# A change to a kernel

A Trainium2 kernel in Tile. Each change is traced through the code before it is run; then its result is given, and at the end why.

## The inputs

From the reference program:

~~~python
kernel_name = 'mk_cond_seq_d2_seqx_r2_9f001e'
~~~

The reference program's inputs, by name, type and shape:

~~~text
x: float32 [8, 512, 512]
cond_1024: float32 [8, 512]
mask_BxSxSx11_ik0: int32 [8, 512, 512, 11]
L0_cond_W_self: float32 [512, 1024]
L0_cond_b_self: float32 [512]
L0_cond_w_bias: float32 [11]
L0_cond_b_bias: float32 []
L0_cond_Wq: float32 [2, 512, 512]
L0_cond_bq: float32 [2, 512]
L0_cond_Wk: float32 [2, 512, 512]
L0_cond_bk: float32 [2, 512]
L0_cond_Wout: float32 [2, 16, 32, 512]
L0_cond_bout: float32 [2, 512]
L1_cond_ln_g: float32 [512]
L1_cond_ln_b: float32 [512]
L1_cond_Wg: float32 [512, 512]
L1_cond_bg: float32 [512]
L1_cond_Wb: float32 [512, 512]
L1_cond_bb: float32 [512]
L1_cond_Wqkv: float32 [1536, 512]
L1_cond_bqkv: float32 [1536]
L1_cond_Wp: float32 [512, 512]
L1_cond_bp: float32 [512]
L1_cond_W1: float32 [2048, 512]
L1_cond_b1: float32 [2048]
L1_cond_W2: float32 [512, 2048]
L1_cond_b2: float32 [512]
~~~

## The kernel

This version passes the check below. Parts that the changes do not touch are left out, as marked.

~~~python
import math
from contextlib import ExitStack
import concourse.bass as bass
import concourse.tile as tile
from concourse import mybir
from concourse.masks import make_identity
from concourse._compat import with_exitstack
F32 = mybir.dt.float32
BF16 = mybir.dt.bfloat16
I32 = mybir.dt.int32
AF = mybir.ActivationFunctionType
ALU = mybir.AluOpType
AX = mybir.AxisListType
PSUM = bass.MemoryType.PSUM
DRAM = bass.MemoryType.DRAM
B, N, F = 8, 512, 512
P = 128
C = N // P
H = 16
DH = F // H
HG = H // 4
NG = 20
D2 = 2 * NG
HM = H * D2
KB = HM // P
L = 11
BH = B // 2
MH = BH * NG
BIG = 9000000000000000.0
EPS = 1e-05
COLS = ["bk0", "bk1", "bq0", "bq1", "b_self", "b_q", "b_k", "b_v"]
GATE_VECS = ["bg", "bb", "ln_g", "ln_b"]
ROW_BP, ROW_BOUT = 0, 1
@with_exitstack
def graph_then_self_attention(ctx: ExitStack, tc: tile.TileContext, x, x_t, near, near_t, labels, w_self_t, wq, wk_t,
                              wout_t, wg_t, wb_t, wqkv_t, wp_t, cols, gate_vecs, rows, out):
    nc = tc.nc
    def blocks(ap):
        return ap.rearrange("(c p) f -> p c f", p=P)
    const = ctx.enter_context(tc.tile_pool(name="const", bufs=1))
    dram = ctx.enter_context(tc.tile_pool(name="dram", bufs=1, space=DRAM))
    ident = const.tile([P, P], F32, name="ident")
    make_identity(nc, ident)
    nv = len(COLS) * C
    vec = const.tile([P, nv + C * DH + L + 1], F32, name="vec")
# ... lines 46 to 48 left out
    minus_half = const.tile([P, C], F32, name="minus_half")
    nc.vector.memset(minus_half, -0.5)
    gates_t = const.tile([P, 2, C, B], F32, name="gates_t")
    gates = dram.tile([B, 2, F], F32, name="gates")
    mid = dram.tile([B, N, F], F32, name="mid")
    q_d = dram.tile([B, HM], F32, name="q_d")
    vo_d = dram.tile([B, 2, NG, F], F32, name="vo_d")
    wring = ctx.enter_context(tc.tile_pool(name="wring", bufs=4))
    xp = ctx.enter_context(tc.tile_pool(name="xp", bufs=3))
    turned = ctx.enter_context(tc.tile_pool(name="turned", bufs=2))
    feat = ctx.enter_context(tc.tile_pool(name="feat", bufs=1))
    kv = ctx.enter_context(tc.tile_pool(name="kv", bufs=2))
    qk0 = ctx.enter_context(tc.tile_pool(name="qk0", bufs=1))
    small = ctx.enter_context(tc.tile_pool(name="small", bufs=4))
    att_scale = 1.0 / math.sqrt(F)
    W1 = []
    def weight(name, src):
        t = wring.tile([P, C, F], F32, tag="w", name=name)
        nc.sync.dma_start(t, blocks(src))
        return t
    XQ, Z, HT, Q, K, V, AO, GATE, STATS, PAIRS = {}, {}, {}, {}, {}, {}, {}, {}, {}, {}
    def statistics(src, name):
        st = small.tile([P, 6], F32, tag="st", name=f"st_{name}")
        nc.vector.bn_stats(st, src)
        mv = small.tile([P, 2], F32, tag="mv", name=f"mv_{name}")
        nc.vector.bn_aggr(mv, st)
        nc.vector.tensor_scalar(mv[:, 1:2], mv[:, 1:2], EPS, None, ALU.add)
        nc.gpsimd.tensor_tensor(mv[:, 1:2], mv[:, 1:2], minus_half[:, 0:1], ALU.pow)
        STATS[name] = mv
    def fetch(b):
        XQ[b] = xp.tile([P, C, F], F32, tag="x", name=f"xq_{b}")
        nc.sync.dma_start(XQ[b], blocks(mid[b]))
    def norm_stats(b, c, src=None):
        statistics((src or XQ[b])[:, c, :], f"{b}_{c}")
    def norm(b, c, src=None):
        if c == 0:
            Z[b] = turned.tile([P, C, F], F32, tag="turned", name=f"z_{b}")
        mv = STATS[f"{b}_{c}"]
        nc.vector.tensor_scalar(Z[b][:, c, :], (src or XQ[b])[:, c, :], mv[:, 0:1], mv[:, 1:2], ALU.subtract, ALU.mult)
    def bias(b, c):
        nc.gpsimd.tensor_tensor(XQ[b][:, c, :], XQ[b][:, c, :], bp_bc, ALU.add)
    def turn(b, f):
        if f == 0:
            pool = turned if b == 1 else feat
            HT[b] = pool.tile([P, C, N], F32, tag="turned" if b == 1 else "feat", name=f"ht_{b}")
        pz = bank(f"pz_{b}_{f}")
        for c in range(C):
            nc.tensor.transpose(pz[:, c * P:(c + 1) * P], Z[b][:, c, f * P:(f + 1) * P], ident)
        factor, term = (gates_t[:, i, f, b:b + 1] for i in range(2))
        nc.scalar.activation(HT[b][:, f, :], pz, AF.Identity, bias=term, scale=factor)
    class Group:
        def __init__(self, name, stationary, moving, after):
            self.name, self.stationary, self.moving, self.after = name, stationary, moving, after
        def half(self, n):
            if n == 0:
                self.out = bank(self.name)
            for k in (2 * n, 2 * n + 1):
                nc.tensor.matmul(self.out, self.stationary(k), self.moving(k), start=(k == 0), stop=(k == C - 1))
            if n == 1:
                self.after(self.out)
    def q_or_k(i, f):
        def after(out):
            if f == 0:
                dst = qk0.tile([P, N], F32, tag="qk"[i], name=f"{'qk'[i]}_0_0")
            else:
                if f < 3:
                    PAIRS[i, 0, f // 2] = qkp.tile([P, 2, N], F32, tag="qk"[i], name=f"{'qk'[i]}_0_pair_{f // 2}")
# ... lines 116 to 119 left out
            else:
                nc.vector.tensor_scalar(dst, out, b_col, None, ALU.add)
            (Q, K)[i][0, f] = dst
        return Group(f"pqk_0_{i}_{f}", lambda k: W1[i][:, k, f * P:(f + 1) * P], lambda k: HT[0][:, k, :], after)
    def value(c):
        def after(out):
            if c == 0:
                V[0] = kv.tile([P, C, HM], F32, tag="kv", name="v_0")[:, :, 0:F]
            nc.scalar.copy(V[0][:, c, :], out)
        return Group(f"pv1_0_{c}", lambda k: HT[0][:, k, c * P:(c + 1) * P], lambda k: W1[2][:, k, :], after)
    M = F // 2
    def quarter(t, p, q):
        return t[:, 2 * p:2 * p + 2, M * q:M * (q + 1)]
    with ExitStack() as l0:
        w0 = l0.enter_context(tc.tile_pool(name="w0", bufs=1))
        two = l0.enter_context(tc.tile_pool(name="two", bufs=2))
        three = l0.enter_context(tc.tile_pool(name="three", bufs=3))
        pro = l0.enter_context(tc.tile_pool(name="pro", bufs=1))
        feat01 = l0.enter_context(tc.tile_pool(name="feat01", bufs=1))
        ps = l0.enter_context(tc.tile_pool(name="ps0", bufs=4, space=PSUM))
        ps_p = l0.enter_context(tc.tile_pool(name="ps_p", bufs=2, space=PSUM))
        l0.enter_context(tc.manual_schedule())
        def bank(name):
            return ps.tile([P, 512], F32, tag="bank", name=name)
        def pair(name):
            return ps_p.tile([P, 2, 512], F32, tag="pair", name=name)
        vtk = three.tile([P, C, 2 * MH], F32, tag="t", name="vtk")
        ws = w0.tile([P, C, F], F32, name="ws")
# ... lines 148 to 151 left out
        zeros = two.tile([P, N], F32, tag="live", name="zeros")[:, 0:2 * P]
# ... lines 153 to 156 left out
        WO = [xp.tile([P, C, F], F32, tag="x", name="wo_0"), feat.tile([P, C, F], F32, tag="feat", name="wo_1")]
        X = {}
        def load_x(b):
            X[b] = xp.tile([P, C, F], F32, tag="x", name=f"x_{b}")
            nc.sync.dma_start(X[b], blocks(x[b]))
        VT, LIVE, SF, QR = {}, {}, {}, {}
        def load_vt(b):
            VT[b] = turned.tile([P, C, N], F32, tag="turned", name=f"vt_{b}")
            for cut in (slice(0, 2), slice(2, C)) if b == 0 else (slice(0, C),):
                nc.sync.dma_start(VT[b][:, cut], blocks(x_t[b])[:, cut])
        load_vt(0)
        wc = weight("wc", w_self_t[F:2 * F, :])
        x_kv = wring.tile([MH, 2, F], F32, tag="w", name="x_kv")
        nc.sync.dma_start(x_kv, near.rearrange("i m f -> m i f"))
        load_x(0)
        def room(name):
            return w0.tile([P, 3 * C * HM], F32, tag="kq3", name=name)
        WK = {}
        for d in range(2):
            WK[d] = weight(f"wk{d}", wk_t[d])
        gate_vec = pro.tile([P, len(GATE_VECS), P], F32, name="gate_vec")
        head = pro.tile([P, 4], F32, name="head")
# ... lines 179 to 181 left out
        MASK, ADD, LABELS = {}, {}, {}
        nothing = pro.tile([P, 1], F32, name="nothing")
        nc.vector.memset(nothing, 0.0)
        def load_labels(b, halves=(0, 1)):
            for i in halves:
                LABELS[b, i] = two.tile([P, 2, D2 * L], I32, tag="labels", name=f"labels_{b}_{i}")
                nc.sync.dma_start(LABELS[b, i], labels[b, i * N // 2:(i + 1) * N // 2, :].rearrange("(c p) m -> p c m", p=P))
        def edges(b, c, halves=(0, 1)):
            if c == 0 and 0 in halves:
                MASK[b] = two.tile([P, C, D2], F32, tag="mask", name=f"mask_{b}")
                ADD[b] = two.tile([P, C, D2], F32, tag="add", name=f"add_{b}")
            src = LABELS[b, c // 2][:, c % 2, :].rearrange("p (m l) -> p m l", l=L)
            weighted = src.bitcast(F32)
            total = two.tile([P, D2], F32, tag="total", name=f"total_{b}_{c}_{halves[0]}")
            if 0 in halves:
                nc.vector.tensor_reduce(total, src, AX.X, ALU.add)
                nc.vector.tensor_tensor(MASK[b][:, c, :], total, nothing.to_broadcast([P, D2]), ALU.is_gt)
            if 1 not in halves:
                return
            nc.vector.tensor_tensor(weighted, src, edge_bc[:, None, 0:L].to_broadcast([P, D2, L]), ALU.mult)
            nc.vector.tensor_reduce(total, weighted, AX.X, ALU.add)
            nc.vector.tensor_tensor(ADD[b][:, c, :], total, edge_bc[:, L:L + 1].to_broadcast([P, D2]), ALU.add)
        def far_away(b):
            far = two.tile([P, C, D2], F32, tag="far", bufs=1, name=f"far_{b}")
            nc.vector.tensor_scalar(far, MASK[b], 1.0, BIG, ALU.subtract, ALU.mult)
            nc.vector.tensor_tensor(ADD[b], ADD[b], far, ALU.add)
        vo = w0.tile([P, 2, KB, P], F32, name="vo")
        nc.gpsimd.memset(vo, 0.0)
        def by_cond(out, w):
            for k in range(C):
                for j in range(4):
                    nc.tensor.matmul(out[DH * j:DH * (j + 1), :], cond_sb[:, k, :], w[:, k, j * P:(j + 1) * P],
                                     start=(k == 0), stop=(k == C - 1))
        def to_columns(src):
            return src.rearrange("p (j r) -> p j r", j=4)[:, :, 0:B]
        LT = {}
        def live_sums(b):
            sums = two.tile([P, C], F32, tag="sums", name=f"sums_{b}")
            for c in range(C):
                nc.scalar.activation(X[b][:, c, :], X[b][:, c, :], AF.Copy, accum_out=sums[:, c:c + 1])
            LT[b] = two.tile([P, C], F32, tag="lt", name=f"lt_{b}")
            nc.vector.tensor_scalar(LT[b], sums, 0.0, None, ALU.not_equal)
        def live_of(b):
            pl = bank(f"pl_{b}") if b else pair("pl_0")[:, 0, :]
            for c in range(C):
                nc.tensor.transpose(pl[:, c * P:(c + 1) * P], LT[b][:, c:c + 1].to_broadcast([P, P]), ident)
            LIVE[b] = two.tile([P, N], F32, tag="live", name=f"live_{b}")
            nc.scalar.copy(LIVE[b], pl)
        def self_feat_main(b, blocks_of_f):
            if 0 in blocks_of_f:
                pool, tag = (feat, "feat") if b % 3 == 2 else (feat01, f"feat{b % 3}")
                SF[b] = pool.tile([P, C, N], F32, tag=tag, name=f"sf_{b}")
            psf = {f: bank(f"psf_{b}_{f}") for f in blocks_of_f}
            for k in range(C):
                for f in blocks_of_f:
                    nc.tensor.matmul(psf[f], ws[:, k, f * P:(f + 1) * P], VT[b][:, k, :], start=(k == 0), stop=(k == C - 1))
            return psf
        def self_feat_rest(b, psf):
            for f in psf:
                o = SF[b][:, f, :]
                nc.scalar.activation(o, LIVE[b], AF.Identity, bias=col["b_self"][:, f:f + 1], scale=cond_c[:, f, b:b + 1])
                nc.vector.tensor_tensor(o, psf[f], o, ALU.add)
        def self_feat(b, blocks_of_f):
            self_feat_rest(b, self_feat_main(b, blocks_of_f))
        parts = l0.enter_context(tc.tile_pool(name="parts", bufs=1))
        SA, TB, Y0, TO_ADD0 = {}, {}, {}, []
        def a0(p, q):
            return quarter(ws, q, p)
        def weight_sums0(n):
            SA[n] = a0(1, 0) if n == 2 else parts.tile([P, 2, M], F32, name=f"s{n + 1}_self")
            x0, x1, how = ((a0(1, 0), a0(1, 1), ALU.add), (SA.get(0), a0(0, 0), ALU.subtract),
                           (a0(0, 0), a0(1, 0), ALU.subtract), (a0(0, 1), SA.get(1), ALU.subtract))[n]
            nc.vector.tensor_tensor(SA[n], x0, x1, how)
        def turned_sums(b, n):
            B11, B12, B21, B22 = (quarter(VT[b], p, q) for p in range(2) for q in range(2))
            TB[n] = {0: B12, 3: B21}.get(n) or parts.tile([P, 2, M], F32, tag=f"t{n}", name=f"ts{n + 1}_{b}")
            x0, x1 = ((B12, B11), (B22, TB.get(0)), (B22, B12), (B21, TB.get(1)))[n]
            nc.gpsimd.tensor_tensor(TB[n], x0, x1, ALU.subtract)
        def self_feat_product(b, n):
            if n == 1:
                pool, tag = (feat, "feat") if b % 3 == 2 else (feat01, f"feat{b % 3}")
                SF[b] = pool.tile([P, C, N], F32, tag=tag, name=f"sf_{b}")
            a = {1: lambda: a0(0, 0), 2: lambda: a0(0, 1), 3: lambda: SA[3], 4: lambda: a0(1, 1), 5: lambda: SA[0],
                 6: lambda: SA[1], 7: lambda: SA[2]}[n]()
            t = {1: lambda: quarter(VT[b], 0, 0), 2: lambda: quarter(VT[b], 1, 0), 3: lambda: quarter(VT[b], 1, 1),
                 4: lambda: TB[3], 5: lambda: TB[0], 6: lambda: TB[1], 7: lambda: TB[2]}[n]()
            o = bank(f"psf_{b}_p{n}").rearrange("p (m n) -> p m n", m=2)
            for m in range(2):
                for k in range(2):
                    nc.tensor.matmul(o[:, m, :], a[:, k, m * P:(m + 1) * P], t[:, k, :], start=(k == 0), stop=(k == 1))
            if n in (1, 6, 7):
                less = Y0.get(b)
                Y0[b] = parts.tile([P, 2, M], F32, tag="y", bufs=2, name=f"ys{n}_{b}")
                if n == 1:
                    nc.scalar.copy(Y0[b], o)
                    for f in range(C):
                        nc.scalar.activation(SF[b][:, f, :], LIVE[b], AF.Identity, bias=col["b_self"][:, f:f + 1],
                                             scale=cond_c[:, f, b:b + 1])
                else:
                    nc.vector.tensor_tensor(Y0[b], o, less, ALU.add)
                for p, q in {1: ((0, 0),), 6: ((0, 1),), 7: ((1, 0), (1, 1))}[n]:
                    TO_ADD0.append((quarter(SF[b], p, q), Y0[b]))
            for p, q in {2: ((0, 0),), 3: ((0, 1),), 4: ((1, 0),), 5: ((1, 1), (0, 1))}.get(n, ()):
                nc.vector.tensor_tensor(quarter(SF[b], p, q), o, quarter(SF[b], p, q), ALU.add)
        def q_row(b):
            QR[b] = two.tile([P, HM], F32, tag="q_row", name=f"q_row_{b}")
            nc.sync.dma_start(QR[b], q_d[b].partition_broadcast(P))
        sums_kv = pro.tile([MH, 2], F32, name="sums_kv")
        sfk = pro.tile([P, C, 2 * MH], F32, name="sfk")
        psk = [pair(f"psk_{i}") for i in range(2)]
        for k in range(C):
            for f in range(C):
                o = psk[f // 2][:, f % 2, :2 * MH]
                nc.tensor.matmul(o, ws[:, k, f * P:(f + 1) * P], vtk[:, k, :], start=(k == 0), stop=(k == C - 1))
        load_labels(0)
        BOUT = []
        for d in range(2):
            nc.sync.dma_start(WO[d], blocks(wout_t[d]))
            t = (three if d else two).tile([P, KB, P], F32, tag="t" if d else "wt", name=f"bout_{d}")
            BOUT.append(t.rearrange("p i n -> p (i n)")[:MH, :F])
            nc.sync.dma_start(BOUT[d], rows[ROW_BOUT + d].partition_broadcast(MH))
        scale = 1.0 / math.sqrt(DH)
        bks = pro.tile([P, 2, HG], F32, name="bks")
        bqh = pro.tile([P, 2, HG, 4], F32, name="bqh")
        for d in range(2):
            nc.vector.tensor_scalar(bks[:, d, :], col[f"bk{d}"], scale, None, ALU.mult)
            for g in range(HG):
                nc.vector.tensor_scalar(bqh[:, d, g, :], head, col[f"bq{d}"][:, g:g + 1], None, ALU.mult)
        first = self_feat_main(0, (0,))
        pcw = bank("pcw")
        by_cond(pcw[:, 2 * MH:2 * MH + P], wc)
        cond_r = two.tile([P, KB, P], F32, tag="wt", name="cond_r")[:, 0, :]
        nc.vector.tensor_copy(cond_r, pcw[:, 2 * MH:2 * MH + P])
        nc.vector.tensor_reduce(sums_kv, x_kv, AX.X, ALU.add)
        nc.vector.tensor_scalar(sums_kv, sums_kv, 0.0, None, ALU.not_equal)
        live_sums(0)
        WQ = {(d, 0): weight(f"wq{d}_0", wq[d]) for d in range(2)}
        nc.sync.dma_start(gate_vec, gate_vecs)
        load_x(1)
        first.update(self_feat_main(0, (1,)))
        for i in range(2):
            nc.tensor.transpose(pcw[:, i * MH:(i + 1) * MH], sums_kv[:, i:i + 1].to_broadcast([MH, P]), ident[:MH, :MH])
        nc.tensor.transpose(pcw[:, 2 * MH:2 * MH + P], cond_r, ident)
        cond_c = pro.tile([P, C, B], F32, name="cond_c")
        nc.vector.tensor_copy(cond_c, to_columns(pcw[:, 2 * MH:2 * MH + P]))
        nc.vector.tensor_tensor(sfk.rearrange("p f (b m) -> p f b m", b=B),
                                pcw[:, None, 0:2 * MH].rearrange("p o (b m) -> p o b m", b=B).to_broadcast([P, C, B, NG]),
                                cond_c.unsqueeze(3).to_broadcast([P, C, B, NG]), ALU.mult)
        for f in range(C):
            nc.vector.scalar_tensor_tensor(sfk[:, f, :], psk[f // 2][:, f % 2, :2 * MH], col["b_self"][:, f:f + 1], sfk[:, f, :],
                                           ALU.add, ALU.add)
        first.update(self_feat_main(0, (2,)))
        live_of(0)
        self_feat_rest(0, first)
        self_feat(0, (3,))
        for c in range(C):
            edges(0, c)
        far_away(0)
        load_vt(1)
        load_labels(1)
        kt = pro.tile([P, 2, HG, 2 * MH], F32, name="kt")
        made = kv.tile([P, C, HM], F32, tag="kv", name="made").rearrange("p c m -> p (c m)")
        nk = B * HG * D2
        kqb = made[:4, 0:nk]
        for d in range(2):
            for g2 in range(2):
                pk = pair(f"pk_{d}_{g2}")
                for g in (2 * g2, 2 * g2 + 1):
                    o = pk[:, g % 2, :2 * MH]
                    for k in range(C):
                        nc.tensor.matmul(o, WK[d][:, k, g * P:(g + 1) * P], sfk[:, k, :], start=(k == 0), stop=(k == C - 1))
                for g in (2 * g2, 2 * g2 + 1):
                    o = pk[:, g % 2, :2 * MH]
                    nc.scalar.activation(kt[:, d, g, :], o, AF.Identity, bias=bks[:, d, g:g + 1], scale=scale)
        for d in range(2):
            pb = pair(f"pb_{d}")
            for g in range(HG):
                nc.tensor.matmul(pb[:4, g // 2, (g % 2) * 2 * MH:(g % 2 + 1) * 2 * MH], bqh[:, d, g, :], kt[:, d, g, :],
                                 start=True, stop=True)
            for g in range(HG):
                nc.scalar.copy(kqb.rearrange("p (b g e) -> p b g e", b=B, g=HG)[:, :, g, d * NG:(d + 1) * NG],
                               pb[:4, g // 2, (g % 2) * 2 * MH:(g % 2 + 1) * 2 * MH].rearrange("p (b m) -> p b m", b=B))
        for j in range(4):
            nc.sync.dma_start(q_d.rearrange("b (g j e) -> b g j e", g=HG, j=4)[:, :, j, :].unsqueeze(0),
                              kqb[j:j + 1, :].rearrange("p (b g e) -> p b g e", b=B, g=HG))
        for b in range(2):
            q_row(b)
        KQ = {}
        def keys(half, f, d):
            if f == 0 and d == 0:
                most = room(f"kq3_{half}").rearrange("p (b f e) -> p b f e", b=3, f=C)
                last = kv.tile([P, C, HM], F32, tag="kv", name=f"kq1_{half}")
                for i in range(3):
                    KQ[BH * half + i] = most[:, i]
                KQ[BH * half + 3] = last
                KQ[half, "most"] = most
            most, last = KQ[half, "most"], KQ[BH * half + 3]
            name = f"pq_{half}_{f}_{d}"
            pq = [bank(f"{name}_{j}") for j in range(4)] if d and half else [t[:, j] for t in (pair(name), pair(f"{name}_")) for j in range(2)]
            for g in range(HG):
                for j in range(4):
                    on = slice(DH * j, DH * (j + 1))
                    nc.tensor.matmul(pq[j][:, g * MH:(g + 1) * MH], WQ[d, half][on, g, f * P:(f + 1) * P],
                                     kt[on, d, g, half * MH:(half + 1) * MH], start=True, stop=True)
            for j in range(4):
                src = pq[j][:, :HG * MH].rearrange("p (g b m) -> p g b m", g=HG, b=BH)
                copy = nc.scalar.copy if j % 2 else nc.vector.tensor_copy
                copy(most[:, :, f, :].rearrange("p b (g j e) -> p g j b e", g=HG, j=4)[:, :, j, :, d * NG:(d + 1) * NG],
                     src[:, :, 0:3, :])
                copy(last[:, f, :].rearrange("p (g j e) -> p g j e", g=HG, j=4)[:, :, j, d * NG:(d + 1) * NG],
                     src[:, :, 3, :])
        PW = {}
        def out_weights(d, half, ks):
            if 0 in ks:
                PW[d, half] = bank(f"pw_{d}_{half}")
            pw = PW[d, half]
            for k in ks:
                nc.tensor.matmul(pw[:MH, :], sfk[:, k, half * MH:(half + 1) * MH], WO[d][:, k, :], start=(k == 0), stop=(k == C - 1))
            if C - 1 not in ks:
                return
            vot = BOUT[d] if half else (three if d else two).tile([P, KB, P], F32, tag="t" if d else "wt", name=f"vot_{d}").rearrange(
                "p i n -> p (i n)")[:MH, :F]
            nc.vector.tensor_tensor(vot, pw[:MH, :], BOUT[d], ALU.add)
            for b in range(BH):
                nc.sync.dma_start(vo_d[BH * half + b, d], vot[NG * b:NG * (b + 1), :])
        def load_vo(b):
            src = vo_d[b].rearrange("d m f -> (d m) f")
            for h in range(H):
                r, end = h * D2, (h + 1) * D2
                while r < end:
                    i = r // P
                    to = min(end, (i + 1) * P)
                    at = DH * h - 96 * i
                    nc.sync.dma_start(vo[r - i * P:to - i * P, b % 2, i, at:at + DH],
                                      src[r - h * D2:to - h * D2, DH * h:DH * (h + 1)])
                    r = to
        T, WT = {}, {}
        def scores0(b, c):
            cut = slice(c * P, (c + 1) * P)
            pss = pair(f"pss_{b}_{c}")
            for i in range(2):
                on = slice(i * HM // 2, (i + 1) * HM // 2)
                o = pss[:, i, :HM // 2]
                for k in range(C):
                    nc.tensor.matmul(o, SF[b][:, k, cut], KQ[b][:, k, on], start=(k == 0), stop=(k == C - 1))
            t = three.tile([P, H, D2], F32, tag="t", name=f"t_{b}_{c}")
            nh = H // 2
            for i in range(2):
                nc.vector.tensor_tensor(t[:, i * nh:(i + 1) * nh], pss[:, i, :HM // 2].rearrange("p (h e) -> p h e", h=nh),
                                        QR[b][:, i * HM // 2:(i + 1) * HM // 2].rearrange("p (h e) -> p h e", h=nh), ALU.add)
            nc.gpsimd.tensor_tensor(t, t, MASK[b][:, c, None].to_broadcast([P, H, D2]), ALU.mult)
            T[b, c] = t
        def add_edges(b, c, engine=nc.gpsimd):
            engine.tensor_tensor(T[b, c], T[b, c], ADD[b][:, c, None].to_broadcast([P, H, D2]), ALU.add)
        def less_top(b, c):
            t = T[b, c]
            tv = t.rearrange("p h (d m) -> p (h d) m", d=2)
            top = three.tile([P, 2 * H, 1], F32, tag="top", name=f"top_{b}_{c}")
            nc.vector.tensor_reduce(top, tv, AX.X, ALU.max)
            nc.gpsimd.tensor_tensor(tv, tv, top.to_broadcast([P, 2 * H, NG]), ALU.subtract)
        def normalize0(b, c):
            nc.scalar.activation(T[b, c], T[b, c], AF.Exp)
            tv = T[b, c].rearrange("p h (d m) -> p (h d) m", d=2)
            den = three.tile([P, 2 * H, 1], F32, tag="den", name=f"den_{b}_{c}")
            nc.vector.tensor_reduce(den, tv, AX.X, ALU.add)
            nc.vector.reciprocal(den, den)
            nc.gpsimd.tensor_tensor(tv, tv, den.to_broadcast([P, 2 * H, NG]), ALU.mult)
        def turn_weights(b, c):
            flat = T[b, c].rearrange("p h e -> p (h e)")
            pt = pair(f"ptw_{b}_{c}").rearrange("p a n -> p (a n)")
            for i in range(KB):
                nc.tensor.transpose(pt[:, i * P:(i + 1) * P], flat[:, i * P:(i + 1) * P], ident)
            wt = two.tile([P, KB, P], F32, tag="wt", name=f"wt_{b}_{c}")
            nc.scalar.copy(wt, pt[:, :KB * P].rearrange("p (i n) -> p i n", i=KB))
            WT[b, c] = wt
        def result0(b, c):
            cut = slice(c * P, (c + 1) * P)
            po = bank(f"po_{b}_{c}")
            for g in range(HG):
                nc.tensor.matmul(po[:, g * P:(g + 1) * P], SF[b][:, g, cut], ident, is_transpose=True, start=(g == 0), stop=False)
            for i in range(KB):
                nc.tensor.matmul(po[:, 96 * i:96 * i + P], WT[b, c][:, i, :], vo[:, b % 2, i, :], start=False, stop=(i == KB - 1))
            nc.vector.scalar_tensor_tensor(X[b][:, c, :], po, 0.0, X[b][:, c, :], ALU.max, ALU.add)
            nc.sync.dma_start(mid[b, c * P:(c + 1) * P, :], X[b][:, c, :])
        def gate_vectors():
            pg = bank("pg")
            for i in range(2):
                by_cond(pg[:, i * P:(i + 1) * P], WG[i])
            gb = two.tile([P, KB, P], F32, tag="wt", name="gb")
            nc.vector.tensor_tensor(gb[:, 0:2, :], pg[:, 0:2 * P].rearrange("p (i n) -> p i n", i=2), gate_vec[:, 0:2, :], ALU.add)
            nc.vector.tensor_tensor(gb[:, 2:4, :], gb[:, 0:1, :].to_broadcast([P, 2, P]), gate_vec[:, 2:4, :], ALU.mult)
            nc.vector.tensor_tensor(gb[:, 3, :], gb[:, 3, :], gb[:, 1, :], ALU.add)
            return gb
        def gate_columns(gb):
            pr = bank("pr")
            for i in range(2):
                nc.tensor.transpose(pr[:, i * P:(i + 1) * P], gb[:, 2 + i, :], ident)
            for i in range(2):
                nc.scalar.copy(gates_t[:, i], to_columns(pr[:, i * P:(i + 1) * P]))
            for j in range(4):
                nc.sync.dma_start(gates[:, :, j * P:(j + 1) * P], gb[DH * j:DH * j + B, 2:4, :])
        for n in range(2 * C):
            d, f = n % 2, n // 2
            keys(0, f, d)
            half, d = divmod(f, 2)
            out_weights(d, half, (2 * (n % 2), 2 * (n % 2) + 1))
            if n == 3:
                load_vo(0)
        load_x(2)
        live_sums(1)
        slots = [(b, c) for b in range(B) for c in range(C)]
        scores0(*slots[0])
        add_edges(*slots[0])
        less_top(*slots[0])
        scores0(*slots[1])
        add_edges(*slots[1])
        normalize0(*slots[0])
        less_top(*slots[1])
        for c in (0, 1):
            edges(1, c)
        live_of(1)
        self_feat(1, (0, 1))
        load_vt(2)
        turned_sums(2, 2)
        for n, (b, c) in enumerate(slots):
            turn_weights(b, c)
            if n + 3 == len(slots):
                scores0(*slots[n + 2])
            if n + 1 < len(slots):
                normalize0(*slots[n + 1])
            if n + 3 < len(slots):
                scores0(*slots[n + 2])
            if n + 2 < len(slots):
                add_edges(*slots[n + 2], nc.vector if n + 3 == len(slots) else nc.gpsimd)
            if c == 1 and b + 2 < B:
                live_sums(b + 2)
            if n < 2:
                self_feat(1, (c + 2,))
            elif b + 1 + c // 2 < B:
                for i in ((4, 5), (3,), (1, 2), (6, 7))[c]:
                    self_feat_product(b + 1 + c // 2, i)
            if 26 <= n < len(slots) - 2:
                less_top(*slots[n + 2])
            if c == 1 and b + 3 < B:
                load_vt(b + 3)
            if n in (10, 11, 12, 13):
                keys(1, n - 10, 0)
            if n in (24, 25):
                for f in (2 * (n - 24), 2 * (n - 24) + 1):
                    turn(0, f)
            group = {26: lambda: q_or_k(0, 0), 27: lambda: q_or_k(1, 0), 29: lambda: value(0), 30: lambda: value(1),
                     31: lambda: value(2)}.get(n, lambda: None)()
            if group:
                group.half(0)
                if n < 30:
                    group.half(1)
            if n == 10:
                gate_columns(gb)
            result0(b, c)
            if c == 1 and b + 2 < B:
                live_of(b + 2)
            if n >= 30:
                group.half(1)
            if b + 1 + c // 2 < B:
                edges(b + 1 + c // 2, (c + 2) % 4, (0,))
            if 15 <= n < 19:
                norm_stats(0, n - 15, early)
            if n < 26:
                less_top(*slots[n + 2])
            if n in (10, 11, 12, 13):
                keys(1, n - 10, 1)
            if b + 1 + c // 2 < B:
                edges(b + 1 + c // 2, (c + 2) % 4, (1,))
            if c == 1:
                if b + 1 < B:
                    far_away(b + 1)
                    load_vo(b + 1)
                if b + 2 < B:
                    load_labels(b + 2, (1,))
            if c == 0 and b + 2 < B:
                load_labels(b + 2, (0,))
            if c == 2 and b + 2 < B:
                q_row(b + 2)
            if c == C - 1 and b + 3 < B:
                load_x(b + 3)
            if n == 4:
                WG = [weight("wg", wg_t), weight("wb", wb_t)]
            if n == 8:
                gb = gate_vectors()
                WQ.update({(d, 1): weight(f"wq{d}_1", wq[d]) for d in range(2)})
            if n < 2:
                for i in ((0, 1), (3, 2))[n]:
                    weight_sums0(i)
            if b + 2 + c // 3 < B:
                turned_sums(b + 2 + c // 3, (0, 1, 3, 2)[c])
            if TO_ADD0:
                sf, y = TO_ADD0.pop(0)
                nc.vector.tensor_tensor(sf, y, sf, ALU.add)
            if n in (17, 18, 19, 24):
                i = min(n - 17, 3)
                W1.append(weight(f"w1_{i}", (*(wqkv_t[i] for i in range(3)), wp_t)[i]))
            if n in (23, 28):
                fetch((n - 23) // 5)
            if n == 9:
                early = weight("early", mid[0])
            for i in {21: (0,), 22: (1,), 23: (2, 3)}.get(n, ()):
                norm(0, i, early)
    w1 = ctx.enter_context(tc.tile_pool(name="w1", bufs=1, reuse_waits="tile"))
    qkp = ctx.enter_context(tc.tile_pool(name="qkp", bufs=3, reuse_waits="tile"))
    aop = ctx.enter_context(tc.tile_pool(name="aop", bufs=3, reuse_waits="tile"))
    gp = ctx.enter_context(tc.tile_pool(name="gp", bufs=1, reuse_waits="tile"))
    op = ctx.enter_context(tc.tile_pool(name="op", bufs=2, reuse_waits="tile"))
    ep = ctx.enter_context(tc.tile_pool(name="ep", bufs=8, reuse_waits="tile"))
    tp = ctx.enter_context(tc.tile_pool(name="tp", bufs=8, reuse_waits="tile"))
    ps_g = ctx.enter_context(tc.tile_pool(name="ps_g1", bufs=3, space=PSUM))
    ps_a = ctx.enter_context(tc.tile_pool(name="ps_a1", bufs=1, space=PSUM))
    ps_s = ctx.enter_context(tc.tile_pool(name="ps_s1", bufs=2, space=PSUM))
    def bank(name):
        return ps_g.tile([P, 512], F32, tag="bank", name=name)
    wp = W1[3]
    bp_bc = w1.tile([P, F], F32, name="bp_bc")
    bv = w1.tile([P, C], F32, name="bv")
    hx = ctx.enter_context(tc.tile_pool(name="hx", bufs=1, reuse_waits="tile"))
    hp = ctx.enter_context(tc.tile_pool(name="hp", bufs=1, reuse_waits="tile"))
    SUMS = {}
    def a_(i, p, q):
        return quarter(W1[i], q, p)
    def weight_sums(i, n):
        if n == 2 and i < 3:
            SUMS[i, 2] = a_(i, 1, 0)
        else:
            SUMS[i, n] = w1.tile([P, 2, M], F32, name=f"s{n + 1}_{i}")
        x0, x1, how = ((a_(i, 1, 0), a_(i, 1, 1), ALU.add), (SUMS.get((i, 0)), a_(i, 0, 0), ALU.subtract),
                       (a_(i, 0, 0), a_(i, 1, 0), ALU.subtract), (a_(i, 0, 1), SUMS.get((i, 1)), ALU.subtract))[n]
        nc.vector.tensor_tensor(SUMS[i, n], x0, x1, how)
    def token_sums(b, n):
        SUMS["t", n] = (qk0.tile([P, N], F32, tag="qk"[n], name=f"t{n + 1}_{b}").rearrange("p (k n) -> p k n", k=2) if n < 2
                        else hx.tile([P, 2, M], F32, tag=f"t{n}", name=f"t{n + 1}_{b}"))
        x0, x1 = ((quarter(HT[b], 0, 1), quarter(HT[b], 0, 0)), (quarter(HT[b], 1, 1), SUMS.get(("t", 0))),
                  (quarter(HT[b], 1, 1), quarter(HT[b], 0, 1)), (quarter(HT[b], 1, 0), SUMS.get(("t", 1))))[n]
        nc.gpsimd.tensor_tensor(SUMS["t", n], x0, x1, ALU.subtract)
    def output_sums(b, n):
        B12 = quarter_of_outputs(b, 0, 1)
        x0 = quarter_of_outputs(b, *((0, 1), (1, 1), (1, 1), (1, 0))[n])
        x1 = (quarter_of_outputs(b, 0, 0), SUMS.get(("o", 0)), B12, SUMS.get(("o", 1)))[n]
        SUMS["o", n] = B12 if n == 2 else quarter_of_outputs(b, 1, 0) if n == 3 else hp.tile([P, 2, M], F32, tag=f"t{n}", name=f"to{n + 1}_{b}")
        nc.gpsimd.tensor_tensor(SUMS["o", n], x0, x1, ALU.subtract)
    def quarter_of_outputs(b, p, q):
        return AO["pair", b, p][:, :, M * q:M * (q + 1)]
    b_less = w1.tile([P, 2, 2], F32, name="b_less")
    def product(b, i, n):
        a = {1: lambda: a_(i, 0, 0), 2: lambda: a_(i, 0, 1), 3: lambda: SUMS[i, 3], 4: lambda: a_(i, 1, 1),
             5: lambda: SUMS[i, 0], 6: lambda: SUMS[i, 1], 7: lambda: SUMS[i, 2]}[n]()
        t = {1: lambda: quarter(HT[b], 0, 0), 2: lambda: quarter(HT[b], 1, 0), 3: lambda: quarter(HT[b], 1, 1), 4: lambda: SUMS["t", 3],
             5: lambda: SUMS["t", 0], 6: lambda: SUMS["t", 1], 7: lambda: SUMS["t", 2]}[n]()
        out = bank(f"pst_{b}_{i}_{n}").rearrange("p (m n) -> p m n", m=2)
        fixed, moving = (t, a) if i == 2 else (a, t)
        for m in range(2):
            for k in range(2):
                nc.tensor.matmul(out[:, m, :], fixed[:, k, m * P:(m + 1) * P], moving[:, k, :], start=(k == 0), stop=(k == 1))
        if i == 2 and n == 1:
            V[b] = kv.tile([P, C, HM], F32, tag="kv", name=f"v_{b}")[:, :, 0:F]
        elif n == 1:
            for f in range(C):
                if f % 2 == 0:
                    PAIRS[i, b, f // 2] = qkp.tile([P, 2, N], F32, tag="qk"[i], name=f"{'qk'[i]}_{b}_pair_{f // 2}")
                (Q, K)[i][b, f] = PAIRS[i, b, f // 2][:, f % 2, :]
        def c_(p, q):
            return V[b][:, 2 * q:2 * q + 2, M * p:M * (p + 1)] if i == 2 else PAIRS[i, b, p][:, :, M * q:M * (q + 1)]
        if n == 1 and i < 2:
            bias_2 = col["b_q" if i == 0 else "b_k"][:, 2:4].unsqueeze(2).to_broadcast([P, 2, M])
            nc.vector.tensor_tensor(c_(1, 0), out, bias_2, ALU.add)
        elif n == 1:
            nc.vector.tensor_copy(c_(1, 0), out)
        for dst, src in {2: [((0, 0), (1, 0))], 6: [((1, 0), (1, 0))], 5: [((1, 1), (1, 0))], 3: [((0, 1), (1, 1))],
                         4: [((1, 0), (1, 0))], 7: [((1, 1), (1, 1)), ((1, 0), (1, 0))]}.get(n, ()):
            if i < 2 and n in (2, 3):
                for j in range(2):
                    nc.vector.scalar_tensor_tensor(c_(*dst)[:, j, :], out[:, j, :], b_less[:, i, j:j + 1], c_(*src)[:, j, :], ALU.add, ALU.add)
            else:
                nc.vector.tensor_tensor(c_(*dst), out, c_(*src), ALU.add)
    Y, TO_ADD = {}, []
    def add_gathered():
        for residual, y in TO_ADD:
            nc.gpsimd.tensor_tensor(residual, y, residual, ALU.add)
        TO_ADD.clear()
    def output_product(b, n):
# ... lines 669 to 676 left out
        def c_(p, q):
            return XQ[b][:, 2 * q:2 * q + 2, M * p:M * (p + 1)]
        if n in (1, 6, 7):
            before = Y.get(b)
            Y[b] = hp.tile([P, 2, M], F32, tag="y", bufs=2, name=f"y{n}_{b}")
# ... lines 682 to 689 left out
    def load_gate(b):
        pool, tag, shape = (turned, "turned", [P, C, F]) if b == B - 1 else (gp, "gate", [P, 2, F])
        GATE[b] = pool.tile(shape, F32, tag=tag, name=f"gate_{b}")[:, 0:2, :]
        nc.sync.dma_start(GATE[b], gates[b].partition_broadcast(P))
    def project(b, c, n):
        if c == 0 and n == 0:
            load_gate(b)
        out = bank(f"ppj_{b}_{c}_{n}")[:, 0:M]
        on = slice(n * M, (n + 1) * M)
        for k in range(C):
            nc.tensor.matmul(out, AO[b, k][:, c * P:(c + 1) * P], wp[:, k, on], start=(k == 0), stop=(k == C - 1))
        h1 = XQ[b][:, c, :]
        nc.vector.tensor_tensor(h1[:, on], out, h1[:, on], ALU.add)
    O = {}
    def finish(b, c, part):
# ... lines 705 to 707 left out
        elif part == "norm":
            mv = STATS[f"h1_{b}_{c}"]
            o = O[b, c] = op.tile([P, F], F32, tag="o", name=f"o_{b}_{c}")
# ... lines 711 to 717 left out
    def finish_last():
        b, c = B - 1, C - 1
        h1, gate = XQ[b][:, c, :], GATE[b]
        st = small.tile([P, 2, 6], F32, tag="st2", bufs=1, name="st_last")
        mv = small.tile([P, 2], F32, tag="mv", name="mv_last")
        o, rest = (op.tile([P, F], F32, tag="o", name=name) for name in ("o_last", "rest"))
# ... lines 724 to 733 left out
        nc.vector.bn_aggr(mv, st)
        nc.vector.tensor_scalar(mv[:, 1:2], mv[:, 1:2], EPS, None, ALU.add)
        nc.gpsimd.tensor_tensor(mv[:, 1:2], mv[:, 1:2], minus_half[:, 0:1], ALU.pow)
        nc.vector.scalar_tensor_tensor(o, h1, mv[:, 0:1], gate[:, 0, :], ALU.subtract, ALU.mult)
# ... lines 738 to 743 left out
    S, E, ET, TOP, DEN, PAO = {}, {}, {}, {}, {}, {}
    def scores(n):
        b, g, c = steps[n]
        S[n] = [ps_s.tile([P, 2, N], F32, tag="s", name=f"s_{n}_{pair}") for pair in range(2)]
        for j in range(4):
            on = slice(DH * j, DH * (j + 1))
            nc.tensor.matmul(S[n][j // 2][:, j % 2, :], Q[b, g][on, c * P:(c + 1) * P], K[b, g][on, :], start=True, stop=True)
    def tops(n, pair):
        if pair == 0:
            TOP[n] = small.tile([P, 4], F32, tag="top", name=f"top_{n}")
            DEN[n] = small.tile([P, 4], F32, tag="den", name=f"den_{n}")
            E[n] = []
        nc.vector.tensor_reduce(TOP[n][:, 2 * pair:2 * pair + 2], S[n][pair], AX.X, ALU.max, negate=True)
    def exps(n, pair):
        for j in (2 * pair, 2 * pair + 1):
            e = ep.tile([P, N], F32, tag="e", name=f"e_{n}_{j}")
            nc.scalar.activation(e, S[n][pair][:, j % 2, :], AF.Exp, bias=TOP[n][:, j:j + 1], accum_out=DEN[n][:, j:j + 1])
            E[n].append(e)
    def normalize(n, pair):
        at = slice(2 * pair, 2 * pair + 2)
        nc.vector.reciprocal(DEN[n][:, at], DEN[n][:, at])
        for j in (2 * pair, 2 * pair + 1):
            engine = nc.vector if n + 1 == len(steps) and j == 3 else nc.gpsimd
            engine.tensor_scalar(E[n][j], E[n][j], DEN[n][:, j:j + 1], att_scale, ALU.mult, ALU.mult)
    def turn_probs(n, j, copy):
        pt = bank(f"pt1_{n}_{j}")
        for k in range(C):
            nc.tensor.transpose(pt[:, k * P:(k + 1) * P], E[n][j][:, k * P:(k + 1) * P], ident)
        et = ET[n, j] = tp.tile([P, C, P], F32, tag="et", name=f"et_{n}_{j}")
        copy(et, pt.rearrange("p (k n) -> p k n", k=C))
    def weigh(n):
# ... lines 775 to 778 left out
        elif c == 0 or last:
            PAO[b, g] = ps_a.tile([P, 512], F32, tag="pao", name=f"pao_{b}_{g}_{c}")
        at = slice(c * P, (c + 1) * P)
# ... lines 782 to 786 left out
    def outputs(n):
        b, g, c = steps[n]
        last = b == B - 1
        at = slice(c * P, (c + 1) * P)
        if c == (0 if last else C - 1):
            if not last:
                if g % 2 == 0:
                    AO["pair", b, g // 2] = aop.tile([P, 2, N], F32, tag="ao", name=f"ao_{b}_pair_{g // 2}")
                AO[b, g] = AO["pair", b, g // 2][:, g % 2, :]
            else:
                if g == 0:
                    AO[b] = feat.tile([P, C, N], F32, tag="feat", name=f"ao_{b}")
# ... lines 799 to 803 left out
    def made(i, *ns):
        return [("product", i, n) for n in ns]
# ... lines 806 to 810 left out
    JOBS = {0: own + made(v, 1, 2, 6, 5, 3, 7, 4) + made(q, 1, 2, 6, 5) + made(k, 1, 2, 6) + [None] + made(q, 3) + end}
    for b in range(1, B - 1):
        JOBS[b] = (late[:1] + [None] + late[1:] + [("output", 1, n) for n in (2, 3, 6, 7, 4)] + made(v, 1) + [None]
                   + made(v, 2, 6, 5, 3, 7, 4) + made(q, 1, 2, 6, 5) + made(k, 1) + [None] + made(k, 2, 6) + made(q, 3) + [None] + end)
    JOBS[B - 2][14:] = (made(q, 1, 2) + [None] + made(q, 6, 5) + made(k, 1) + [None] + made(k, 2, 6) + made(q, 3) + [None]
                        + made(k, 5, 3) + made(q, 4) + [None] + made(q, 7) + made(k, 4) + made(k, 7))
    JOBS[B - 1] = [("late", v, 4), None, ("late", v, 7)]
    for block in ((B - 2, 0), (B - 2, 1), (B - 2, 2), (B - 2, 3), (B - 1, 0), (B - 1, 1), (B - 1, 2)):
        for n in range(2):
            JOBS[B - 1] += [("project",) + block + (n,)] + [None] * (len(JOBS[B - 1]) > 3)
    FINISH = {}
    for b in range(1, B):
# ... lines 823 to 828 left out
    SUMS_AT = {3: 0, 4: 1, 5: 2, 6: 3}
    OUTPUT_SUMS_AT = {1: (1, 1), 2: (1, 2), 3: (1, 3), 10: (0, 0)}
    OWN = {}
    def finish_parts(part):
        for block in FINISH.get((b, at), ()):
            if block[2] == part:
                finish(*block)
    def job(b, slot):
        what = JOBS[b][slot] if slot < len(JOBS[b]) else None
        if what is None:
            return
        kind, *of = what
# ... lines 841 to 853 left out
    with tc.manual_schedule():
        nc.vector.tensor_scalar(bv, col["b_v"], att_scale, None, ALU.mult)
        for i, name in enumerate(("b_q", "b_k")):
            nc.vector.tensor_tensor(b_less[:, i, :], col[name][:, 0:2], col[name][:, 2:4], ALU.subtract)
# ... lines 858 to 954 left out
def kernel(**inputs):
# ... lines 956 to 959 left out
    def columns(v):
        return v.reshape(C, P).T
# ... lines 962 to 975 left out
    edge = np.tile(np.concatenate([a["L0_cond_w_bias"], a["L0_cond_b_bias"].reshape(1)]), (P, 1))
    arrays = {
# ... lines 978 to 991 left out
        "gate_vecs": gate_vecs.reshape(P, len(GATE_VECS), P),
        "rows": np.concatenate([a["L1_cond_bp"][None], a["L0_cond_bout"]], axis=0),
    }
    nc = bacc.Bacc("TRN2", target_bir_lowering=False, num_devices=1, dynamic_dma_scratch_size=1024)
    given, args = {}, []
    for name, v in arrays.items():
        v = np.ascontiguousarray(v)
        given[f"in_{name}"] = v
        args.append(nc.dram_tensor(f"in_{name}", v.shape, mybir.dt.from_np(v.dtype), kind="ExternalInput").ap())
    args.append(nc.dram_tensor("out", (B, N, F), F32, kind="ExternalOutput").ap())
# ... lines 1002 to 1006 left out
~~~

## The check

Each version is built for the chip and then run in the instruction-level simulator with its race detector on. The run must end, and the outputs must be finite and agree with the reference within bounds. A version can fail by a data race, a semaphore race, a deadlock, NaN or inf, wrong values, a read of memory that it has not written, or a refusal by the build. The simulator fills memory that was never written with NaN and refuses most reads of bytes that still belong to an earlier tile. Tile gives a tile its slot at its first write; tiles of one tag take their slots in the order in which the code first writes them, while other ready work may be reordered; a deadlock over slots is found when the kernel is built. The race detector takes semaphore waits and drains, with what follows from them, as order. Queue order serves between TensorE's matmuls and transposes, except in the row-tile case below; on another engine it does not order a compute instruction's write after an earlier compute instruction's read, whatever the distance. It also counts as data races, when nothing orders them, two engines on one PSUM bank and 32-partition quadrant, reads included; two matmuls from different row tiles of one tiling mode into one bank and quadrant; and two Pool instructions in which different Q7 cores both read or both write the same 16 partitions, the cores being counted from each operand's start partition. A wait on an engine's compute instruction covers its earlier compute instructions. Most reads of SBUF or PSUM bytes last written under another tensor's name are refused, padding included.

## Change 1, to the kernel above

~~~diff
--- before.py
+++ after.py
@@ -283,6 +283,10 @@
                     TO_ADD0.append((quarter(SF[b], p, q), Y0[b]))
             for p, q in {2: ((0, 0),), 3: ((0, 1),), 4: ((1, 0),), 5: ((1, 1), (0, 1))}.get(n, ()):
                 nc.vector.tensor_tensor(quarter(SF[b], p, q), o, quarter(SF[b], p, q), ALU.add)
+        def add_gathered0(some=None):
+            for sf, y in TO_ADD0[:some]:
+                nc.vector.tensor_tensor(sf, y, sf, ALU.add)
+            del TO_ADD0[:some]
         def q_row(b):
             QR[b] = two.tile([P, HM], F32, tag="q_row", name=f"q_row_{b}")
             nc.sync.dma_start(QR[b], q_d[b].partition_broadcast(P))
@@ -339,6 +343,10 @@
         far_away(0)
         load_vt(1)
         load_labels(1)
+        for i in (0, 1, 3, 2):
+            weight_sums0(i)
+        for i in (2, 0, 1):
+            turned_sums(1, i)
         kt = pro.tile([P, 2, HG, 2 * MH], F32, name="kt")
         made = kv.tile([P, C, HM], F32, tag="kv", name="made").rearrange("p c m -> p (c m)")
         nk = B * HG * D2
@@ -500,9 +508,13 @@
         for c in (0, 1):
             edges(1, c)
         live_of(1)
-        self_feat(1, (0, 1))
+        for i in (1, 2, 6, 7):
+            self_feat_product(1, i)
+            if i == 2:
+                turned_sums(1, 3)
+                add_gathered0()
         load_vt(2)
-        turned_sums(2, 2)
+        add_gathered0()
         for n, (b, c) in enumerate(slots):
             turn_weights(b, c)
             if n + 3 == len(slots):
@@ -516,7 +528,8 @@
             if c == 1 and b + 2 < B:
                 live_sums(b + 2)
             if n < 2:
-                self_feat(1, (c + 2,))
+                for i in ((5, 3), (4,))[n]:
+                    self_feat_product(1, i)
             elif b + 1 + c // 2 < B:
                 for i in ((4, 5), (3,), (1, 2), (6, 7))[c]:
                     self_feat_product(b + 1 + c // 2, i)
@@ -569,14 +582,11 @@
             if n == 8:
                 gb = gate_vectors()
                 WQ.update({(d, 1): weight(f"wq{d}_1", wq[d]) for d in range(2)})
-            if n < 2:
-                for i in ((0, 1), (3, 2))[n]:
-                    weight_sums0(i)
+            if n == 0:
+                turned_sums(2, 2)
             if b + 2 + c // 3 < B:
                 turned_sums(b + 2 + c // 3, (0, 1, 3, 2)[c])
-            if TO_ADD0:
-                sf, y = TO_ADD0.pop(0)
-                nc.vector.tensor_tensor(sf, y, sf, ALU.add)
+            add_gathered0(1)
             if n in (17, 18, 19, 24):
                 i = min(n - 17, 3)
                 W1.append(weight(f"w1_{i}", (*(wqkv_t[i] for i in range(3)), wp_t)[i]))
~~~

### Trace

1. The diff, hunk by hunk.
 - New helper `add_gathered0(some=None)`: VectorE adds of `TO_ADD0[:some]` into `sf`, then `del TO_ADD0[:some]`.
 - After `load_labels(1)`: `weight_sums0` for 0, 1, 3, 2 (VectorE; writes three `parts` tiles and quarter `a0(1, 0)` of `ws`) and `turned_sums(1, i)` for 2, 0, 1 (Pool; writes tags `t2`, `t1` and a quarter of `VT[1]`).
 - Before the slot loop: `self_feat(1, (0, 1))` becomes products 1, 2, 6, 7 of b=1, with `turned_sums(1, 3)` and a flush after product 2. A second flush follows `load_vt(2)`, and `turned_sums(2, 2)` leaves this place.
 - In the loop at n<2: `self_feat(1, (c + 2,))` becomes products (5, 3) at n=0 and (4,) at n=1.
 - Loop tail: `weight_sums0` is gone from n<2, `turned_sums(2, 2)` sits at n=0, and the single pop becomes `add_gathered0(1)`.

2. Does the in-place write to `ws` destroy a weight still needed whole? `weight_sums0(2)` sets `SA[2] = a0(1, 0)` and writes A11 - A21 there. Whole-`ws` readers are the `psk` matmuls and `self_feat_main(0, ...)` for f = 0, 1, 2, 3, the last through `self_feat(0, (3,))`; all are issued above the new lines. The batch-1 whole readers were `self_feat(1, ...)`, and the diff removes both calls. Remaining readers use `a0(0,0)`, `a0(0,1)`, `a0(1,1)` and `SA`. Tile makes the VectorE write wait for the TensorE reads of `ws`.

3. Order within the weight sums. 0 computes A21 + A22; 1 computes SA[0] - A11; 3 computes A12 - SA[1]; 2 overwrites A21 last. Only 0 and 2 read `a0(1, 0)`, and 0 comes first. Every SA entry is written before product 1.

4. Turned sums for b=1. `load_vt(1)` stands just above, so the bytes have a writer under that name. Call 2 writes `ts3_1` = B22 - B12 with B12 original. Call 0 sets B12 to B12 - B11 in place. Call 1 writes `ts2_1` = B22 - TB[0]. Call 3, which overwrites B21 with B21 - TB[1], comes after product 2, and product 2 is the one that reads `quarter(VT[b], 1, 0)` raw. Product 1 reads B11 and product 3 reads B22, neither of which is ever overwritten.

5. `TB` has no batch key: can a batch-2 entry replace a batch-1 entry too soon?
 - TB[2]: product 7 of b=1 runs before the loop; `turned_sums(2, 2)` is in the tail of n=0.
 - TB[0]: product 5 runs at n=0 in the middle of the body; `turned_sums(2, 0)` is in the tail of n=0.
 - TB[1]: product 6 and `turned_sums(1, 3)` are before the loop; `turned_sums(2, 1)` is at the tail of n=1.
 - TB[3]: product 4 is at n=1; `turned_sums(2, 3)` is at the tail of n=2.
 Each replacement follows its last reader.

6. Batch 2 still needs call 2 before call 0, since call 0 changes B12. At n=0 the text has `if n == 0: turned_sums(2, 2)` directly above `turned_sums(b + 2 + c // 3, ...)`, which is (2, 0) there. `load_vt(2)` is issued before the loop. At n=3 the same line gives (3, 2), after product 7 of b=2 in that trip, as it did before the change.

7. Slots of `parts`. Tags `t1` and `t2` have one slot each: `ts3_1`, then `ts3_2` at n=0; `ts2_1`, then `ts2_2` at n=1. The last accessors of the old tiles (product 7; product 6 and `turned_sums(1, 3)`) precede the new first writes in code, so no wait points forward.

8. Tag `y` has two slots. Product 1 writes `ys1_1` and product 6 writes `ys6_1`, reading `ys1_1`. Product 7 writes `ys7_1`, which needs the slot of `ys1_1`. Would a pending gather still hold it? The flush under `if i == 2` emits the (0, 0) add before product 6, so `ys1_1` is finished with by then. After product 7 the list holds (0,1) with `ys6_1`, and (1,0) and (1,1) with `ys7_1`; the second flush takes all three. The list is then empty until n=2, where product 1 of b=2 pushes one entry and `add_gathered0(1)` takes it. At n=3 three are pushed, and they leave one each at n=3, 4 and 5, ahead of product 1 of b=3 at n=6. On an empty list both the slice and the deletion do nothing.

9. Tag `turned` has two slots: `vt_0`, `vt_1`, then `vt_2` in the first and `vt_3` in the second. `vt_3` is loaded at n=1 by `load_vt(b + 3)`. Batch-1 readers of `vt_1` now reach to product 4 at n=1, which reads TB[3], a view of it. The product stands at `self_feat_product(1, i)`, above `if c == 1 and b + 3 < B`, so the slot wait refers back to earlier code. `vt_2` waits only for batch-0 work.

10. `SF[1]`. Product 1 allocates `sf_1` with tag `feat1` and writes all four f blocks by `activation` from `LIVE[1]`, which `live_of(1)` made directly above. The adds come afterwards: product 2 and the first flush into (0,0); 6, 3 and 5 into (0,1); 7 and 4 into (1,0); 7 and 5 into (1,1). That is the same set of terms as for b ≥ 2, and addition order does not alter the sum beyond rounding. The first reader is `scores0(1, 0)`, slot 4, issued at n=2; product 4 was issued at n=1. The sum is complete.

11. Queues and PSUM. Each `psf_1_p*` tile takes one of four `bank` slots and is fully consumed inside `self_feat_product`. The Trainium skill's PSUM page keeps two engines off one bank and quadrant; the tiles are separate, and each reader waits for its matmuls. The two m groups run one after the other with `start=(k == 0)` in disjoint columns, so the cleared bits of the first finished group do no harm.
 On Pool, the early turned sums wait for the `vt_1` DMA, whose slot is unused by an earlier tile. VectorE weight sums wait for `self_feat(0, (3,))`. Neither waits on later code.

12. Operand rules. Turned sums on Pool touch SBUF only, with all operands on 128 partitions, so each Q7 core keeps its own 16. VectorE reads at most one PSUM input per add. Shapes are all [P, 2, 256]. No tag or pool is added, so SBUF and PSUM totals stay.

13. Weighing. The left-out parts (partly `q_or_k`, `after` and layer-1 code) are not touched by the change. The riskiest new access is the DMA of `vt_3` into the slot of `vt_1` at n=1, closed by product 4 standing above `load_vt(b + 3)`; next is the slot of `ys7_1`, closed by the flush after product 2. No fault remains, and the version is expected to pass.

Verdict before the run: it passes the check (chance of passing: 90 in 100).

### Result

The version passed the check. It also gave the right result on a Trainium2 chip.

## Why change 1 passed

A near version deadlocked:

~~~text
DeadlockException: Deadlock detected!
Tile ys7_1_773 (needed by I-774, InstTensorTensor from kernel.py::281) is waiting for a slot of tag 'y' of pool 'parts' (bufs=2); all of that tag's slots are held by ys1_1_749, ys6_1_766.
If the tiles on a line above must be live at the same time, raise bufs= for their tag or give some of them another tag.
  line 1010, in kernel: with tile.TileContext(nc) as tc:
~~~

From that version to this one:

~~~diff
--- before.py
+++ after.py
@@ -511,5 +511,7 @@
         for i in (1, 2, 6, 7):
             self_feat_product(1, i)
-        turned_sums(1, 3)
+            if i == 2:
+                turned_sums(1, 3)
+                add_gathered0()
         load_vt(2)
         add_gathered0()
~~~

The place where this change could most easily have broken is tag `y` of pool `parts`, which has `bufs=2`. Products 1, 6 and 7 of batch 1 each first write a new `y` tile: `ys1_1`, `ys6_1`, `ys7_1`. The third needs the slot of the first. `ys1_1` has two readers: product 6, as `less`, and the gather queued in `TO_ADD0` for quarter (0, 0).

What keeps it right is the `add_gathered0()` under `if i == 2:`. It emits that gather before product 6, so every reader of `ys1_1` precedes the first write of `ys7_1` in code order. The second flush drains the remaining three entries.

The near version lacked that flush. The only flush stood after `load_vt(2)`, behind product 7. The message says that `ys7_1` waits while both slots "are held by ys1_1_749, ys6_1_766". The gather that would release `ys1_1` came later in the code than the write waiting for its slot. Moving `turned_sums(1, 3)` in the same edit does not touch tag `y`.

The deciding rule is that a slot is freed only after its tile's last accessor, and that under `tc.manual_schedule()`, where VectorE issues in the order written, the queued gather cannot go ahead of the write that waits for its slot; the message agrees with it. The near version gave no program, so nothing reached a chip.

The trace in hindsight. Step 8 decided it: it asks whether a pending gather still holds `ys1_1` when `ys7_1` needs its slot, and closes the question with the flush under `if i == 2`. That is the fault the near version's message reports. Step 13 ranks the `vt_3` load first and this slot only second. Step 13 wrongly calls the `vt_3` load a new access: the diff leaves `load_vt(b + 3)` as it was, and `self_feat(1, (c + 2,))` already read `vt_1` just above it at n=1. Recounted: three entries remain for the second flush, one is pushed at n=2, three at n=3, and product 1 of b=3 falls at n=6. The pass settles the doubts over the `y`, `turned` and `parts` slots in the build; the chip result is also right. Only step 11's claim that no earlier tile used the slot of `vt_1` cannot be seen in full, because prologue lines are left out; the verdict on tag `y` does not rest on them.

To carry over. Under `tc.manual_schedule()`, when deferred adds are moved so that several products of one batch run back to back, check for each rotating tag that every queued reader of the oldest tile is emitted before the first write that reuses its slot.
